# A change to a kernel

A Trainium2 kernel in Tile. Each change is traced through the code before it is run; then its result is given, and at the end why.

## The inputs

From the reference program:

~~~python
kernel_name = 'mk_prb_d1_jaxref_r4_87b623'
~~~

The reference program's inputs, by name, type and shape:

~~~text
L0_attn_x: float32 [16, 512, 256]
L0_attn_Wq: float32 [256, 256]
L0_attn_bq: float32 [256]
L0_attn_Wk: float32 [256, 256]
L0_attn_bk: float32 [256]
L0_attn_Wv: float32 [256, 256]
L0_attn_bv: float32 [256]
L0_attn_Wo: float32 [256, 256]
L0_attn_bo: float32 [256]
L0_ffn_gate_w: float32 [8, 256]
L0_ffn_beta: float32 [8]
L0_ffn_gate_proj_w: float32 [8, 256, 512]
L0_ffn_up_proj_w: float32 [8, 256, 512]
L0_ffn_down_proj_w: float32 [8, 512, 256]
L0_ffn_shared_gate_w: float32 [1, 256, 512]
L0_ffn_shared_up_w: float32 [1, 256, 512]
L0_ffn_shared_down_w: float32 [1, 512, 256]
~~~

## The kernel

This version passes the check below.

~~~python
from contextlib import ExitStack, nullcontext
import concourse.bass as bass
import concourse.tile as tile
from concourse import mybir
from concourse.bass import ts
from concourse.masks import make_identity
from concourse._compat import with_exitstack
FP = mybir.dt.float32
I32 = mybir.dt.int32
AF = mybir.ActivationFunctionType
ALU = mybir.AluOpType
AX = mybir.AxisListType
B, S, D = 16, 512, 256
NH, DK = 16, 16
DA = DK + 1
E, M = 8, 512
P = 128
NT = S // P
TT = B * NT
KC = D // P
MC = M // P
Q = 32
NU = S // Q
WIN = P + Q
QD = 4
NB = 2 * TT + E - 1
SCALE = 1.0 / DK**0.5
MASKED = -10000.0
FAR = -1.0e30
EVERY = 1.0e-9
EPS = 1.0e-5
LOW = -3.0e38
FAINT = -9000.0
TINY = 1.0e-30
@with_exitstack
def block_kernel(ctx: ExitStack, tc: tile.TileContext, a: dict, out: bass.AP):
    nc = tc.nc
    PSUM = bass.MemoryType.PSUM
    const = ctx.enter_context(tc.tile_pool(name="const", bufs=1))
    one = ctx.enter_context(tc.tile_pool(name="one", bufs=1))
    two = ctx.enter_context(tc.tile_pool(name="two", bufs=2))
    three = ctx.enter_context(tc.tile_pool(name="three", bufs=3))
    four = ctx.enter_context(tc.tile_pool(name="four", bufs=4))
    six = ctx.enter_context(tc.tile_pool(name="six", bufs=6))
    dram = ctx.enter_context(tc.tile_pool(name="dram", bufs=1, space=bass.MemoryType.DRAM))
    ps_a = ctx.enter_context(tc.tile_pool(name="ps_a", bufs=5, space=PSUM))
    ps_b = ctx.enter_context(tc.tile_pool(name="ps_b", bufs=2, space=PSUM))
    ps_c = ctx.enter_context(tc.tile_pool(name="ps_c", bufs=1, space=PSUM))
    def bank_a():
        return ps_a.tile([P, 512], FP, tag="a", name="a")
    def bank_b():
        return ps_b.tile([P, 512], FP, tag="b", name="b")
    def bank_c():
        return ps_c.tile([P, 512], FP, tag="c", name="c")
    xn_d = dram.tile([TT * P + P // 2, D], FP, tag="xn_d", name="xn_d")
    xT_d = dram.tile([B, P, KC, S], FP, tag="xT_d", name="xT_d")
    v_d = dram.tile([B, S, D], FP, tag="v_d", name="v_d")
    acc_d = dram.tile([TT * P, D], FP, tag="acc_d", name="acc_d")
    y_d = dram.tile([2 * TT * P + P, D], FP, tag="y_d", name="y_d")
    by_tile = lambda d, b: d[b * S : (b + 1) * S].rearrange("(t p) d -> p t d", p=P)
    PART = KC * M
    def part_tile(i, name):
        return two.tile([P, PART], FP, tag=f"part{i}", name=name)
    NG = 3
    def load_x(bs):
        got = {}
        for i, b in enumerate(bs):
            x_in = part_tile(i, "x_in").rearrange("p (t d) -> p t d", d=D)
            nc.sync.dma_start(out=x_in, in_=a["x"][b].rearrange("(t p) d -> p t d", p=P))
            got[b] = x_in
        return got
    def load(name, shape, src):
        t = const.tile(shape, FP, tag=name, name=name)
        nc.sync.dma_start(out=t, in_=src)
        return t
    x_first = part_tile(0, "x_in").rearrange("p (t d) -> p t d", d=D)
    for t in range(NT):
        nc.sync.dma_start(out=x_first[:, t], in_=a["x"][0, ts(t, P)])
    wq = load("wq", [P, KC, D], a["wq"].rearrange("(c p) n -> p c n", p=P))
    bq = load("bq", [P, 2], a["bq"])
    wk_by = part_tile(0, "wk_by").rearrange("p (k c s n) -> p k c s n", k=KC, c=2, s=2)
    nc.sync.dma_start(
        out=wk_by.rearrange("p k c s n -> p k (c s n)"),
        in_=a["wk"].rearrange("(k p) j n -> p k (j n)", p=P),
    )
    bk_by = load("bk_by", [P, 4], a["bk"])
    NV = NH * DA + E
    wv_by = part_tile(1, "wv_by")[:, : KC * NV].rearrange("p (c n) -> p c n", c=KC)
    nc.sync.dma_start(out=wv_by, in_=a["wv"].rearrange("(c p) n -> p c n", p=P))
    bv_by = part_tile(2, "bv_by")[:, : NH * DA]
    nc.sync.dma_start(out=bv_by, in_=a["bv"].partition_broadcast(P))
    def by_chunk(t, i):
        return t.rearrange("p (c n) -> p c n", c=KC if i < 2 else MC)
    wg, wu, wd = (
        by_chunk(const.tile([P, PART], FP, tag=f"shared{i}", name=f"shared{i}"), i)
        for i in range(3)
    )
    for t, name in ((wg, "sg"), (wu, "su"), (wd, "sd")):
        nc.sync.dma_start(out=t, in_=a[name][0].rearrange("(c p) m -> p c m", p=P))
    bo = load("bo", [P, D], a["bo"].partition_broadcast(P))
    wo = load("wo", [P, KC, D], a["wo"].rearrange("(c p) n -> p c n", p=P))
    beta = load("beta", [P, E], a["beta"].partition_broadcast(P))
    ident = const.tile([P, P], FP, tag="ident", name="ident")
    make_identity(nc, ident)
    ones = const.tile([P, P], FP, tag="ones", name="ones")
    nc.gpsimd.memset(ones, 1.0)
    masked = const.tile([P, 1], FP, tag="masked", name="masked")
    nc.gpsimd.memset(masked, MASKED)
    window = const.tile([P, WIN], FP, tag="window", name="window")
    nc.gpsimd.memset(window, 0.0)
    for g in range(QD):
        rows = window[ts(g, Q)]
        nc.gpsimd.affine_select(
            out=rows, in_=rows, compare_op=ALU.is_ge, fill=FAR,
            base=0, pattern=[[1, WIN]], channel_multiplier=-1,
        )
        nc.gpsimd.affine_select(
            out=rows, in_=rows, compare_op=ALU.is_ge, fill=FAR,
            base=P, pattern=[[-1, WIN]], channel_multiplier=1,
        )
    earlier = const.tile([P, P], FP, tag="earlier", name="earlier")
    nc.gpsimd.memset(earlier, 1.0)
    nc.gpsimd.affine_select(
        out=earlier, in_=earlier, compare_op=ALU.is_gt, fill=0.0,
        base=0, pattern=[[1, P]], channel_multiplier=-1,
    )
    def count(name, pattern, n, by=0, base=0):
        t = const.tile([P, n], FP, tag=name, name=name)
        nc.gpsimd.iota(
            t, pattern=pattern, base=base, channel_multiplier=by,
            allow_small_or_imprecise_dtypes=True,
        )
        return t
    lane = count("lane", [[1, P]], P)
    block_no = count("block_no", [[1, NB]], NB)
    result_no = count("result_no", [[1, 2], [2 * P, TT]], 2 * TT, by=2, base=1)
    result_no = result_no.rearrange("p (k t) -> p k t", k=2)
    unused_no = count("unused_no", [[1, 1]], 1, by=1, base=1 + 2 * TT * P)
    last_first = count("last_first", [[-1, E]], E, base=E)
    wv = const.tile([P, KC, D + E], FP, tag="wv", name="wv")
    bv = const.tile([P, D], FP, tag="bv", name="bv")
    def by_group(to, by):
        for c in range(2):
            nc.gpsimd.tensor_copy(
                to.rearrange("p (g c s d) -> p c s g d", c=2, s=2, d=DK)[:, c],
                by.rearrange("p (c s g e) -> p c s g e", c=2, s=2, e=DA)[:, c, :, :, :DK],
            )
    for kc in range(KC):
        by_group(wv[:, kc, :D], wv_by[:, kc, : NH * DA])
    nc.gpsimd.tensor_copy(wv[:, :, D:], wv_by[:, :, NH * DA :])
    by_group(bv, bv_by)
    wk = const.tile([P, KC, 2, P], FP, tag="wk", name="wk")
    nc.gpsimd.tensor_tensor(wk, wk_by[:, :, :, 0], wk_by[:, :, :, 1], ALU.add)
    bk = const.tile([P, 2], FP, tag="bk", name="bk")
    nc.gpsimd.tensor_tensor(bk, bk_by[:, 0::2], bk_by[:, 1::2], ALU.add)
    logits = const.tile([P, TT, E], FP, tag="logits", name="logits")
    def add_bias(t):
        nc.gpsimd.tensor_tensor(t, t, bo.unsqueeze(1).to_broadcast([P, NT, D]), ALU.add)
    def norm(xs, first=None):
        n = len(xs) * NT
        st = two.tile([P, NG * NT, 6], FP, tag="st", name="st")
        mv = two.tile([P, NG * NT, 2], FP, tag="mv", name="mv")
        for i, x_sb in enumerate(xs.values()):
            for t in range(NT):
                nc.vector.bn_stats(st[:, i * NT + t], x_sb[:, t])
                if t % 2:
                    yield
        for i in range(n):
            nc.vector.bn_aggr(mv[:, i], st[:, i])
        yield
        small = lambda name: two.tile([P, NG * NT], FP, tag=name, name=name)[:, :n]
        var, root, rstd, yy = small("var"), small("root"), small("rstd"), small("yy")
        nc.vector.tensor_scalar_add(var, mv[:, :n, 1], EPS)
        nc.scalar.activation(root, var, AF.Sqrt)
        yield
        nc.vector.reciprocal(rstd, root)
        nc.vector.tensor_mul(yy, rstd, rstd)
        nc.vector.tensor_mul(yy, yy, var)
        nc.vector.tensor_scalar(yy, yy, -0.5, 1.5, ALU.mult, ALU.add)
        nc.vector.tensor_mul(rstd, rstd, yy)
        yield
        for i, (b, x_sb) in enumerate(xs.items()):
            xn = two.tile([P, NT, D], FP, tag="xn", name="xn")
            for t in range(NT):
                j = i * NT + t
                nc.vector.tensor_scalar(
                    xn[:, t], x_sb[:, t], mv[:, j, 0:1], rstd[:, j : j + 1],
                    ALU.subtract, ALU.mult,
                )
                if t % 2:
                    yield
            nc.sync.dma_start(out=by_tile(xn_d, b), in_=xn)
            if not first:
                add_bias(x_sb)
            tag = "xT" if first else "hr"
            xT = two.tile([P, KC, S], FP, tag=tag, name="xT_new")
            for c in range(KC):
                tp = bank_a()
                for t in range(NT):
                    nc.tensor.transpose(tp[:, ts(t, P)], xn[:, t, ts(c, P)], ident)
                nc.scalar.copy(xT[:, c], tp)
            if first:
                first(xT)
            nc.sync.dma_start(out=xT_d[b], in_=xT)
            yield
            v = four.tile([P, NT, D], FP, tag="acc", name="v_new")
            for t in range(NT):
                pv = bank_b()
                for c in range(KC):
                    nc.tensor.matmul(
                        pv[:, : D + E], lhsT=xT[:, c, ts(t, P)], rhs=wv[:, c],
                        start=c == 0, stop=c == KC - 1,
                    )
                nc.vector.tensor_tensor(v[:, t], pv[:, :D], bv, ALU.add)
                nc.scalar.copy(logits[:, b * NT + t], pv[:, D : D + E])
                if t % 2:
                    yield
            nc.sync.dma_start(out=v_d[b].rearrange("(t p) n -> p t n", p=P), in_=v)
            if first:
                load_values(ws[b])
                first_xT[b] = xT
            lane_sums(v)
            yield
            if not first:
                sum_values(b)
                nc.sync.dma_start(out=by_tile(acc_d, b), in_=x_sb)
                begun.add(b)
            normed.add(b)
    vall = const.tile([P, B, KC], FP, tag="vall", name="vall")
    vsum = one.tile([P, D], FP, tag="vsum", name="vsum")
    def lane_sums(v):
        nc.gpsimd.tensor_tensor(vsum, v[:, 0], v[:, 1], ALU.add)
        for t in range(2, NT):
            nc.gpsimd.tensor_tensor(vsum, vsum, v[:, t], ALU.add)
    def sum_values(b):
        pall = bank_b()
        for c in range(KC):
            rows = one.tile([P, 2, QD, DK], FP, tag=f"vsum{c}", name="vsum_c")
            nc.gpsimd.tensor_copy(
                rows, vsum.rearrange("p (g c s d) -> p c s g d", c=2, s=2, d=DK)[:, c]
            )
            nc.tensor.matmul(
                pall[:, c : c + 1], lhsT=rows.rearrange("p s g d -> p (s g d)"),
                rhs=ones[:, 0:1], start=True, stop=True,
            )
        nc.scalar.mul(vall[:, b], pall[:, :KC], EVERY)
    normed, begun, first_xT = set(), set(), {}
    def norms():
        groups = [range(b, min(b + NG, B)) for b in range(1, B, NG)]
        ahead = load_x(groups[0])
        for i in range(len(groups)):
            xs = ahead
            if i + 1 < len(groups):
                ahead = load_x(groups[i + 1])
            yield from norm(xs)
    slots = const.tile([P, TT, 2], I32, tag="slots", name="slots")
    prob = const.tile([P, 2, TT], FP, tag="prob", name="prob")
    expert = const.tile([P, NB], I32, tag="expert", name="expert")
    source = const.tile([P, NB], I32, tag="source", name="source")
    target = const.tile([P, NB], I32, tag="target", name="target")
    no_token = one.tile([P // 2, D], FP, tag="no_token", name="no_token")
    nc.gpsimd.memset(no_token, 0.0)
    nc.sync.dma_start(out=xn_d[TT * P :], in_=no_token)
    def wide(t):
        return t.unsqueeze(2).to_broadcast([P, TT, E])
    def every(t):
        return t.unsqueeze(1).to_broadcast([P, TT, E])
    def route():
        n = TT * E
        area = part_tile(0, "r_a").rearrange("p (k t e) -> p k t e", k=2, e=E)
        hots = part_tile(1, "r_b").rearrange("p (k t e) -> p k t e", k=2, e=E)
        sums = part_tile(2, "r_c")
        flat, per = sums[:, :n], sums[:, n:]
        places = part_tile(0, "r_d")
        upto, place = places[:, :n], places[:, n:]
        done = part_tile(1, "r_e")[:, : NB * (E - 1)].rearrange("p (b e) -> p b e", e=E - 1)
        small = part_tile(2, "r_f")[:, :n].rearrange("p (a k t) -> p a k t", a=4, k=2)
        score, work = area[:, 0], area[:, 1]
        nc.vector.tensor_tensor(score, logits, every(beta), ALU.add)
        pick = []
        chosen = small[:, 0]
        best = one.tile([P, TT], FP, tag="r_best", name="r_best")
        for k in range(2):
            nc.vector.tensor_reduce(best, score, AX.X, ALU.max)
            nc.vector.tensor_tensor(work, score, wide(best), ALU.is_equal)
            yield
            nc.vector.tensor_tensor(work, work, every(last_first), ALU.mult)
            nc.vector.tensor_reduce(best, work, AX.X, ALU.max)
            hot = hots[:, k]
            nc.vector.tensor_tensor(hot, every(last_first), wide(best), ALU.is_equal)
            yield
            nc.vector.tensor_tensor(work, hot, logits, ALU.mult)
            nc.vector.tensor_reduce(chosen[:, k], work, AX.X, ALU.add)
            if k == 0:
                nc.vector.scalar_tensor_tensor(score, hot, LOW, score, ALU.mult, ALU.add)
            pick.append(hot)
            yield
        nc.scalar.activation(prob, chosen, AF.Exp, scale=-1.0)
        nc.vector.tensor_scalar_add(prob, prob, 1.0)
        nc.vector.reciprocal(prob, prob)
        both = flat.rearrange("p (t e) -> p t e", e=E)
        nc.vector.tensor_tensor(both, pick[0], pick[1], ALU.add)
        before, total = bank_a(), bank_a()
        nc.tensor.matmul(before, lhsT=earlier, rhs=flat, start=True, stop=True)
        nc.tensor.matmul(total, lhsT=ones, rhs=flat, start=True, stop=True)
        yield
        nc.vector.tensor_copy(
            per.rearrange("p (e t) -> p t e", e=E), total.rearrange("p (t e) -> p t e", e=E)
        )
        nc.vector.tensor_tensor_scan(
            upto, ones[:, 0:1].to_broadcast([P, E * TT]), per, 0.0, ALU.mult, ALU.add
        )
        by_expert = upto.rearrange("p (e t) -> p e t", e=E)
        ends = one.tile([P, 2, E], FP, tag="r_ends", name="r_ends")
        nc.vector.tensor_copy(ends[:, 0], by_expert[:, :, TT - 1])
        each = one.tile([P, E], FP, tag="r_each", name="r_each")
        nc.vector.tensor_copy(each, ends[:, 0])
        nc.vector.tensor_tensor(each[:, 1:], ends[:, 0, 1:], ends[:, 0, : E - 1], ALU.subtract)
        whole = one.tile([P, E], I32, tag="r_whole", name="r_whole")
        nc.vector.tensor_scalar_add(each, each, float(P - 1))
        nc.vector.tensor_copy(whole, each)
        nc.vector.tensor_scalar(
            whole, whole, 7, 7, ALU.logical_shift_right, ALU.logical_shift_left
        )
        nc.vector.tensor_copy(each, whole)
        nc.vector.tensor_tensor_scan(
            ends[:, 1], ones[:, 0:1].to_broadcast([P, E]), each, 0.0, ALU.mult, ALU.add
        )
        yield
        nc.vector.tensor_tensor(upto, upto, per, ALU.subtract)
        base = by_expert
        nc.vector.tensor_tensor(each[:, 1:], ends[:, 1, : E - 1], ends[:, 0, : E - 1], ALU.subtract)
        nc.vector.tensor_tensor(
            base[:, 1:], base[:, 1:],
            each[:, 1:].unsqueeze(2).to_broadcast([P, E - 1, TT]), ALU.add,
        )
        place = place.rearrange("p (t e) -> p t e", e=E)
        nc.vector.tensor_tensor(
            place, before.rearrange("p (t e) -> p t e", e=E),
            base.rearrange("p e t -> p t e"), ALU.add,
        )
        slot = small[:, 1]
        for k in range(2):
            yield
            nc.vector.tensor_tensor(work, pick[k], place, ALU.mult)
            nc.vector.tensor_reduce(slot[:, k], work, AX.X, ALU.add)
        yield
        nc.vector.tensor_copy(slots, slot.rearrange("p k t -> p t k"))
        part = one.tile([P, 2, TT, 2], I32, tag="r_part", name="r_part")
        nc.vector.tensor_single_scalar(part[:, 0], slots, 7, op=ALU.logical_shift_right)
        nc.vector.tensor_single_scalar(part[:, 1], slots, P - 1, op=ALU.bitwise_and)
        where = small[:, 2:].rearrange("p a k t -> p a (k t)").rearrange(
            "p a (t k) -> p a t k", k=2
        )
        nc.vector.tensor_copy(where, part)
        first = one.tile([P, NB], FP, tag="r_first", name="r_first")
        nc.vector.tensor_scalar_mul(first, block_no, float(P))
        nc.vector.tensor_tensor(
            done, ends[:, 1, : E - 1].unsqueeze(1).to_broadcast([P, NB, E - 1]),
            first.unsqueeze(2).to_broadcast([P, NB, E - 1]), ALU.is_le,
        )
        yield
        nc.vector.tensor_reduce(first, done, AX.X, ALU.add)
        nc.vector.tensor_copy(expert, first)
        yield
        found = bank_b()
        ready = []
        def add_ready():
            for t, k, hot_l, hot_b in ready:
                nc.tensor.matmul(
                    found[:, :NB], lhsT=hot_l, rhs=hot_b,
                    start=t == 0 and k == 0, stop=t == TT - 1 and k == 1,
                )
            ready.clear()
        for t in range(TT):
            pairs_of = []
            for k in range(2):
                hot_l = six.tile([P, P], FP, tag="hot_l", name="hot_l")
                nc.vector.tensor_scalar(
                    hot_l, lane, where[:, 1, t, k : k + 1], None, ALU.is_equal
                )
                hot_b = six.tile([P, NB], FP, tag="hot_b", name="hot_b")
                nc.vector.tensor_scalar(
                    hot_b, block_no, where[:, 0, t, k : k + 1], result_no[:, k, t : t + 1],
                    ALU.is_equal, ALU.mult,
                )
                pairs_of.append((t, k, hot_l, hot_b))
            add_ready()
            ready.extend(pairs_of)
            if t % 2:
                yield
        add_ready()
        unused = first
        nc.vector.tensor_scalar(
            unused, found[:, :NB], 0.0, unused_no, ALU.is_equal, ALU.mult
        )
        nc.vector.tensor_tensor(unused, unused, found[:, :NB], ALU.add)
        nc.vector.tensor_scalar_add(unused, unused, -1.0)
        nc.vector.tensor_copy(target, unused)
        nc.vector.tensor_single_scalar(source, target, 1, op=ALU.logical_shift_right)
    STEP_BLOCKS = (range(0, 5), range(5, 8), range(8, 11), range(11, 14), range(14, NU))
    STEPS = 2 * len(STEP_BLOCKS)
    SEEN = WIN // Q
    ORDER = [*range(0, NU, SEEN), *(k for k in range(NU) if k % SEEN)]
    HALF = QD * DK
    spreads = [const.tile([P, NU, QD, Q], FP, tag=f"spread{c}", name="spread") for c in range(2)]
    for t in spreads:
        nc.gpsimd.memset(t, 0.0)
    spread_v = [const.tile([P, NU, HALF], FP, tag=f"values{s}", name="spread_v") for s in range(2)]
    for t in spread_v:
        nc.gpsimd.memset(t, 0.0)
    def spread(w, c):
        for s in range(2):
            for g in range(QD):
                rows = slice(HALF * s + DK * g, HALF * s + DK * (g + 1))
                nc.sync.dma_start(
                    out=spreads[c][rows, :, g],
                    in_=w["qT"][rows, c].rearrange("p (u q) -> p u q", q=Q),
                )
    def spread_values(w, c):
        for s in range(2):
            for g in range(QD):
                nc.gpsimd.tensor_copy(
                    spread_v[s][ts(g, Q), :, ts(g, DK)], w["v"][ts(g, Q), :, 2 * c + s]
                )
    ws = {b: {"b": b} for b in range(B)}
    def project_queries(w, xT):
        qT = w["qT"] = one.tile([P, 2, S], FP, tag="qT", name="qT")
        for i in range(2):
            pp = bank_a()
            for c in range(KC):
                nc.tensor.matmul(
                    pp, lhsT=wq[:, c, ts(i, P)], rhs=xT[:, c], start=c == 0, stop=c == KC - 1
                )
            nc.vector.tensor_scalar_add(qT[:, i], pp, bq[:, i : i + 1])
    def project_keys(w, xT):
        kT = w["kT"] = two.tile([P, 2, S], FP, tag="kT", name="kT")
        for i in range(2):
            pp = bank_a()
            for c in range(KC):
                nc.tensor.matmul(
                    pp, lhsT=wk[:, c, i],
                    rhs=xT[:, c], start=c == 0, stop=c == KC - 1,
                )
            nc.scalar.activation(kT[:, i], pp, AF.Identity, bias=bk[:, i : i + 1])
    def load_values(w):
        w["v"] = one.tile([P, NU, 4, DK], FP, tag="v", name="v")
        for g in range(QD):
            nc.sync.dma_start(
                out=w["v"][ts(g, Q)],
                in_=v_d[w["b"]].rearrange("(u k) (g i d) -> k u g i d", k=Q, g=QD, i=4)[:, :, g],
            )
    maxima = const.tile([P, B, 4, NU], FP, tag="maxima", name="maxima")
    def weigh(w, group, u, ps, to):
        least = maxima[:, w["b"], group, u : u + 1]
        n = to.shape[1]
        nc.vector.tensor_tensor_reduce(
            out=to, in0=ps, in1=window[:, WIN - n :], scale=-SCALE,
            scalar=-MASKED, op0=ALU.add, op1=ALU.min, accum_out=least,
        )
        nc.scalar.activation(
            to, to, AF.Exp, bias=least, scale=-1.0,
            accum_out=w["den"][:, u, group % 2 : group % 2 + 1],
        )
    def keys_of(u):
        return max(0, Q * u - P), Q * (u + 1)
    def score(w, group, u, ps):
        c, s = group // 2, group % 2
        rows = slice(HALF * s, HALF * (s + 1))
        f, e = keys_of(u)
        nc.tensor.matmul(
            ps, lhsT=spreads[c][rows, u].rearrange("p g q -> p (g q)"),
            rhs=w["kT"][rows, c, f:e], start=True, stop=True,
        )
    def new_sums():
        return two.tile([P, NU, 2], FP, tag="den", name="den")
    def scores(w, c, r):
        ps = [bank_a() for s in range(2)]
        if r == 0:
            w["den"] = new_sums()
        pr = [four.tile([P, 512], FP, tag="probs", name="probs") for s in range(2)]
        spans, at = [], 0
        for u in STEP_BLOCKS[r]:
            f, e = keys_of(u)
            spans.append((u, slice(at, at + e - f)))
            at += e - f
        for u, span in spans:
            for s in range(2):
                score(w, 2 * c + s, u, ps[s][:, span])
        for s in range(2):
            for u, span in spans:
                weigh(w, 2 * c + s, u, ps[s][:, span], pr[s][:, span])
        return pr
    TURNED = WIN * (NU - 1) + Q
    def turn(r, pr, pT):
        def moved(t, at, pattern):
            return bass.AP(tensor=t.tensor, offset=t.offset + at, ap=[t.ap[0], *pattern])
        at = 0
        blocks = STEP_BLOCKS[r]
        if blocks[0] < SEEN - 1:
            for u in blocks:
                n = u + 1
                nc.vector.transpose(
                    moved(pT, Q * u, [[P, n], [1, Q]]), moved(pr, at, [[Q, n], [1, Q]])
                )
                at += Q * n
        else:
            n, first = len(blocks), blocks[0] - SEEN + 1
            nc.vector.transpose(
                moved(pT, Q * blocks[0] + P * first, [[WIN, n], [P, SEEN], [1, Q]]),
                moved(pr, 0, [[WIN, n], [Q, SEEN], [1, Q]]),
            )
    def values(av, turned, ks):
        for k in ks:
            n = Q * min(SEEN, NU - k)
            for s in range(2):
                nc.tensor.matmul(
                    av[HALF * s : HALF * (s + 1), Q * k : Q * k + n], lhsT=spread_v[s][:, k],
                    rhs=turned[s][:, WIN * k : WIN * k + n],
                    start=k == ORDER[0], stop=k == ORDER[-1],
                )
    def invert(den):
        by_rows = one.tile([P, NU, 2], FP, tag="by_rows", name="by_rows")
        for s in range(2):
            for g in range(QD):
                nc.vector.tensor_scalar_max(
                    by_rows[ts(2 * s + g // 2, Q), :, g % 2], den[ts(g, Q), :, s], TINY
                )
        nc.vector.reciprocal(by_rows, by_rows)
        share = four.tile([P, S], FP, tag="probs", name="share")
        nc.vector.transpose(
            share.rearrange("p (u n d) -> p u n d", u=NU, n=2),
            by_rows.unsqueeze(3).to_broadcast([P, NU, 2, DK]),
        )
        return share
    PARTS = 8
    def attention():
        n_chunks, n_steps = 2 * B, len(STEP_BLOCKS)
        turned = [
            const.tile([P, TURNED], FP, tag=f"turned{s}", name="turned") for s in range(2)
        ]
        probs, dens = {}, {}
        for i in range(n_chunks * n_steps + 2):
            j, r = divmod(i, n_steps)
            b, c = min(j // 2, B - 1), j % 2
            w = ws[b] if j < n_chunks else None
            ended = j - 1 if j else None
            if w:
                if r == 1 and c == 0:
                    spread(w, 1)
                probs[i] = scores(w, c, r)
                dens[j] = w["den"]
                if b + 1 < B:
                    behind, n = ws[b + 1], (c - 1) * n_steps + r
                    if n == -2:
                        behind["xT"] = load_turned(b + 1)
                    elif n == 0:
                        project_queries(behind, behind["xT"])
                    elif n == 1:
                        spread(behind, 0)
                        project_keys(behind, behind.pop("xT"))
                    elif n == 2:
                        load_values(behind)
            yield b
            if i - 1 in probs:
                for pr, pT in zip(probs.pop(i - 1), turned):
                    turn((i - 1) % n_steps, pr, pT)
            yield b
            if ended is not None and r == 0:
                av = bank_c()
                if c == 0:
                    ws[ended // 2]["acc"] = load_sums(ended // 2)
            if ended is not None and r == 1:
                w2 = ws[ended // 2]
                if ended % 2 == 0:
                    w2["ctxT"] = one.tile([P, KC, S], FP, tag="ctxT", name="ctxT")
                share = invert(dens.pop(ended))
                nc.vector.tensor_tensor(w2["ctxT"][:, ended % 2], av, share, ALU.mult)
            if w and r == 1:
                spread_values(w, c)
            yield b
            yield b
            if ended is not None and r == 1 and ended % 2:
                output(ended // 2, ws.pop(ended // 2))
            for part in range(4):
                if ended is not None and r == 0:
                    values(av, turned, ORDER[4 * part : 4 * part + 4])
                yield b
    def masked_too():
        unseen = part_tile(2, "unseen")[:, : 2 * S - Q]
        nc.gpsimd.memset(unseen, 0.0)
        for g in range(QD):
            rows = unseen[ts(g, Q)]
            nc.gpsimd.affine_select(
                out=rows, in_=rows, compare_op=ALU.is_ge, fill=1.0,
                base=S - Q, pattern=[[-1, 2 * S - Q]], channel_multiplier=1,
            )
            nc.gpsimd.affine_select(
                out=rows, in_=rows, compare_op=ALU.is_ge, fill=1.0,
                base=P - (S - Q), pattern=[[1, 2 * S - Q]], channel_multiplier=-1,
            )
        def add_block(av, s, u, row, ks):
            turned = four.tile([P, 512], FP, tag="probs", name="row_turned")
            nc.vector.transpose(turned, row)
            for k in ks:
                nc.tensor.matmul(
                    av[HALF * s : HALF * (s + 1), ts(u, Q)], lhsT=spread_v[s][:, k],
                    rhs=turned[:, ts(k, Q)],
                    start=u == 0 and k == ks[0], stop=u == NU - 1 and k == ks[-1],
                )
        for b in range(B):
            w = {"b": b}
            xT = load_turned(b)
            project_queries(w, xT)
            project_keys(w, xT)
            load_values(w)
            ctxT = one.tile([P, KC, S], FP, tag="ctxT", name="ctxT")
            for c in range(2):
                w["den"] = new_sums()
                both = part_tile(0, "both").rearrange("p (k n) -> p k n", k=2)
                av = bank_c()
                spread(w, c)
                spread_values(w, c)
                for s in range(2):
                    group = 2 * c + s
                    for u in range(NU):
                        f, e = keys_of(u)
                        ps = bank_a()
                        score(w, group, u, ps[:, : e - f])
                        row = four.tile([P, 512], FP, tag="probs", name="row")
                        nc.vector.memset(row, 0.0)
                        weigh(w, group, u, ps[:, : e - f], row[:, f:e])
                        add_block(av, s, u, row, range(f // Q, e // Q))
                seen = part_tile(1, "seen")[:, :S]
                nc.scalar.copy(seen, av)
                den = new_sums()
                nc.vector.tensor_copy(den, w["den"])
                nc.vector.tensor_tensor(both[:, 0], seen, invert(w["den"]), ALU.mult)
                av = bank_c()
                for s in range(2):
                    group = 2 * c + s
                    far = one.tile([P, NU], FP, tag="far", name="far")
                    nc.scalar.activation(far, maxima[:, b, group], AF.Exp, bias=masked)
                    for u in range(NU):
                        row = four.tile([P, 512], FP, tag="probs", name="row")
                        at = S - Q - Q * u
                        nc.vector.tensor_scalar_mul(row, unseen[:, at : at + S], far[:, u : u + 1])
                        more = one.tile([P, 1], FP, tag="more", name="more")
                        nc.vector.tensor_reduce(more, row, AX.X, ALU.add)
                        nc.vector.tensor_tensor(
                            den[:, u, s : s + 1], den[:, u, s : s + 1], more, ALU.add
                        )
                        add_block(av, s, u, row, range(NU))
                nc.vector.tensor_tensor(seen, av, seen, ALU.add)
                nc.vector.tensor_tensor(both[:, 1], seen, invert(den), ALU.mult)
                nc.vector.tensor_tensor(ctxT[:, c], both[:, 1], both[:, 0], ALU.subtract)
            acc = four.tile([P, NT, D], FP, tag="acc", name="acc")
            nc.sync.dma_start(out=acc, in_=by_tile(out_rows, b))
            add_context(acc, ctxT)
            nc.sync.dma_start(out=by_tile(out_rows, b), in_=acc)
    def gated(h, pg, pu):
        nc.scalar.activation(h, pg, AF.Tanh, scale=0.5)
        nc.vector.scalar_tensor_tensor(h, h, 1.0, pg, ALU.add, ALU.mult)
        nc.vector.scalar_tensor_tensor(h, h, 0.5, pu, ALU.mult, ALU.mult)
    def gate_up(xT):
        whole = one.tile([P, MC, S], FP, tag="h", name="h")
        h = [whole[:, m] for m in range(MC)]
        for m in range(MC):
            pg, pu = bank_a(), bank_a()
            for wt, ps in ((wg, pg), (wu, pu)):
                for c in range(KC):
                    nc.tensor.matmul(
                        ps, lhsT=wt[:, c, ts(m, P)], rhs=xT[:, c],
                        start=c == 0, stop=c == KC - 1,
                    )
                    if c < KC - 1 or wt is wg:
                        yield
            gated(h[m], pg, pu)
            yield
        return h
    def add_product(acc, t, parts):
        po = bank_b()
        for n, (l, r) in enumerate(parts):
            nc.tensor.matmul(
                po[:, :D], lhsT=l, rhs=r, start=n == 0, stop=n == len(parts) - 1
            )
        nc.vector.tensor_tensor(acc[:, t], po[:, :D], acc[:, t], ALU.add)
    def add_down(acc, h):
        for t0 in range(0, NT, 2):
            order = [(t, m) for m0 in (0, MC - 1) for t in (t0, t0 + 1)
                     for m in range(m0, max(MC - 1, m0 + 1))]
            po = {t0: bank_b(), t0 + 1: bank_b()}
            for n, (t, m) in enumerate(order):
                nc.tensor.matmul(
                    po[t][:, :D], lhsT=h[m][:, ts(t, P)], rhs=wd[:, m],
                    start=m == 0, stop=m == MC - 1,
                )
                if m == MC - 1:
                    nc.vector.tensor_tensor(acc[:, t], po[t][:, :D], acc[:, t], ALU.add)
                if n % 2:
                    yield
    def load_turned(b):
        xT = two.tile([P, KC, S], FP, tag="xT", name="xT")
        nc.sync.dma_start(out=xT, in_=xT_d[b])
        return xT
    parts_of = {b: set() for b in range(B)}
    in_work = set()
    def load_sums(b):
        assert b not in in_work
        in_work.add(b)
        acc = four.tile([P, NT, D], FP, tag="acc", name="acc")
        if b in begun:
            nc.sync.dma_start(out=acc, in_=by_tile(acc_d, b))
        else:
            nc.sync.dma_start(out=acc, in_=by_tile(a["x"].rearrange("b s d -> (b s) d"), b))
            add_bias(acc)
            begun.add(b)
        return acc
    out_rows = out.rearrange("b s d -> (b s) d")
    def store_sums(b, acc, part):
        in_work.remove(b)
        parts_of[b].add(part)
        to = out_rows if len(parts_of[b]) == 3 else acc_d
        nc.sync.dma_start(out=by_tile(to, b), in_=acc)
    def free(b, slots):
        added = PARTS * (b + 1) * STEPS
        return b not in in_work | set(ahead) and (
            "attention" in parts_of[b] or clock[0] + slots < added
        )
    ahead = {}
    def early(b, behind):
        xT = first_xT.pop(b, None) or ahead.pop(b, None) or load_turned(b)
        acc = load_sums(b)
        h = yield from gate_up(xT)
        follow(behind)
        yield from add_down(acc, h)
        store_sums(b, acc, "shared")
    def follow(behind):
        b = behind()
        if b is not None:
            ahead[b] = load_turned(b)
    def add_context(acc, ctxT):
        for t in range(NT):
            add_product(acc, t, [(ctxT[:, c, ts(t, P)], wo[:, c]) for c in range(KC)])
    def output(b, w):
        ctxT, acc = w["ctxT"], w["acc"]
        for c in range(KC):
            nc.scalar.activation(
                ctxT[:, c], ctxT[:, c], AF.Identity, bias=vall[:, b, c : c + 1]
            )
        add_context(acc, ctxT)
        store_sums(b, acc, "attention")
    def experts():
        gathered, turned, weights, hidden, made, sums = {}, {}, {}, {}, {}, {}
        issued = [None]
        def fetch_weights(i, which):
            with tc.issue_after(issued[0].ins) if issued[0] else nullcontext():
                e = nc.sync.value_load(expert[0:1, i : i + 1], min_val=0, max_val=E - 1)
                for j in which:
                    t = by_chunk(part_tile(j, "w"), j)
                    issued[0] = nc.sync.dma_start(
                        out=t,
                        in_=a[("gp", "up", "dp")[j]][bass.ds(e, 1)].rearrange(
                            "o (c p) m -> p (o c) m", p=P
                        ),
                    )
                    weights[i, j] = t
        def gather(i):
            g = three.tile([P, D], FP, tag="xg", name="xg")
            nc.gpsimd.indirect_dma_start(
                out=g, out_offset=None, in_=xn_d,
                in_offset=bass.IndirectOffsetOnAxis(ap=source[:, i : i + 1], axis=0),
            )
            gathered[i] = g
        def turn(i):
            g = gathered.pop(i)
            tp = bank_b()
            for c in range(KC):
                nc.tensor.transpose(tp[:, ts(c, P)], g[:, ts(c, P)], ident)
            gT = two.tile([P, KC, P], FP, tag="xgT", name="xgT")
            nc.scalar.copy(gT.rearrange("p c q -> p (c q)"), tp[:, : KC * P])
            turned[i] = gT
        def half_hidden(i, which, half):
            if i not in hidden:
                hidden[i] = bank_a(), bank_a()
            for m in range(half * MC // 2, (half + 1) * MC // 2):
                for c in range(KC):
                    nc.tensor.matmul(
                        hidden[i][which][:, ts(m, P)],
                        lhsT=weights[i, which][:, c, ts(m, P)], rhs=turned[i][:, c],
                        start=c == 0, stop=c == KC - 1,
                    )
        def gate(i):
            turned.pop(i)
            del weights[i, 0], weights[i, 1]
            h = two.tile([P, KC, S], FP, tag="hr", name="hr")[:, 0]
            gated(h, *hidden.pop(i))
            made[i] = h
        def half_down(i, half):
            if half == 0:
                sums[i] = bank_b()
            po = sums[i]
            for m in range(half * MC // 2, (half + 1) * MC // 2):
                nc.tensor.matmul(
                    po[:, :D], lhsT=made[i][:, ts(m, P)], rhs=weights[i, 2][:, m],
                    start=m == 0, stop=m == MC - 1,
                )
            if half == 1:
                y = three.tile([P, D], FP, tag="y", name="y")
                nc.scalar.copy(y, sums.pop(i)[:, :D])
                nc.gpsimd.indirect_dma_start(
                    out=y_d, out_offset=bass.IndirectOffsetOnAxis(
                        ap=target[:, i : i + 1], axis=0
                    ),
                    in_=y, in_offset=None,
                )
                del made[i], weights[i, 2]
        fetch_weights(0, range(3))
        for i in range(2):
            gather(i)
        turn(0)
        for i in range(NB + 1):
            if i + 2 < NB:
                gather(i + 2)
            if i + 1 < NB:
                fetch_weights(i + 1, range(2))
            if i < NB:
                half_hidden(i, 0, 0)
                yield
                half_hidden(i, 0, 1)
                yield
                half_hidden(i, 1, 0)
                yield
                half_hidden(i, 1, 1)
                gate(i)
                yield
            if i + 1 < NB:
                turn(i + 1)
            if i >= 1:
                half_down(i - 1, 0)
                yield
                half_down(i - 1, 1)
                yield
            if i + 1 < NB:
                fetch_weights(i + 1, [2])
    def endings():
        added = []
        def add():
            b, half, acc, y = added.pop()
            tiles = slice(NT // 2 * half, NT // 2 * (half + 1))
            weight = prob[:, :, b * NT : (b + 1) * NT][:, :, tiles].rearrange("p k t -> p t k")
            nc.gpsimd.tensor_tensor(
                y, y, weight.unsqueeze(3).to_broadcast([P, NT // 2, 2, D]), ALU.mult
            )
            for k in range(2):
                nc.gpsimd.tensor_tensor(acc[:, tiles], acc[:, tiles], y[:, :, k], ALU.add)
            if half:
                store_sums(b, acc, "routed")
        left = set(range(B))
        while left or added:
            ready = [b for b in left if free(b, 20)] if all_routed else []
            if not ready:
                if added:
                    add()
                yield
                continue
            b = min(ready, key=lambda b: ("attention" in parts_of[b], b))
            left.remove(b)
            acc = load_sums(b)
            for half in range(2):
                y = two.tile([P, NT // 2, 2, D], FP, tag="xn", name="y_in")
                r0 = 2 * P * (b * NT + NT // 2 * half)
                nc.sync.dma_start(
                    out=y.rearrange("p t k d -> p t (k d)"),
                    in_=y_d[r0 : r0 + P * NT].rearrange("(t p k) d -> p t (k d)", p=P, k=2),
                )
                yield
                yield
                if added:
                    add()
                added.append((b, half, acc, y))
                yield
                if half == 0:
                    yield
    def background():
        yield from norms()
        yield from route()
    def filling():
        rest = list(range(B))
        def behind():
            if not routed:
                ready = [b for b in rest[:1] if b in normed]
            else:
                ready = [b for b in rest if free(b, 50)]
            return max(ready, key=lambda b: (b > now[0], b)) if routed and ready else (
                ready[0] if ready else None
            )
        while not routed:
            while rest[0] not in normed:
                yield None
            yield from early(rest.pop(0), behind)
        ahead.clear()
        for n, _ in enumerate(experts()):
            if n == NB * 6 - 8:
                follow(behind)
            yield None
        all_routed.append(True)
        while rest:
            b = next(iter(ahead), None)
            if b is None:
                b = behind()
            if b is None:
                yield None
                continue
            rest.remove(b)
            yield from early(b, behind)
    all_routed, now, clock = [], [0], [0]
    def test_maxima():
        top = one.tile([P, 1], FP, tag="top", name="top")
        nc.vector.tensor_reduce(top, maxima.rearrange("p b i u -> p (b i u)"), AX.X, ALU.max)
        row = bank_b()
        nc.tensor.transpose(row[:1, :P], top, ident)
        nc.vector.tensor_reduce(top[:1], row[:1, :P], AX.X, ALU.max)
        nc.vector.tensor_single_scalar(top[:1], top[:1], -FAINT, op=ALU.is_ge)
        again = one.tile([1, 1], I32, tag="again", name="again")
        nc.vector.tensor_copy(again, top[:1])
        return again
    def first_projections(xT):
        project_queries(ws[0], xT)
        spread(ws[0], 0)
        project_keys(ws[0], xT)
    for _ in norm({0: x_first}, first_projections):
        pass
    routed = []
    behind, fill, ends = background(), filling(), endings()
    slots_in_all = PARTS * (B * STEPS + 2)
    pace, owed = (NB * 6 + B * 24) / (slots_in_all - 4), 0.0
    for n, now[0] in enumerate(attention()):
        clock[0] = n
        if not routed and n % 8 in (0, 2, 4, 6, 7):
            if next(behind, routed) is routed:
                routed.append(True)
        owed += pace
        while owed >= 1:
            owed -= 1
            next(fill, None)
        next(ends, None)
        if n == 8:
            sum_values(0)
        if n == PARTS * (B * STEPS + 1):
            again = test_maxima()
    for _ in fill:
        pass
    for _ in ends:
        pass
    with tc.If(nc.values_load(again, min_val=0, max_val=1) > 0):
        masked_too()
def _laid_out(i):
    import numpy as np
    f = np.float32
    heads = lambda w: np.asarray(w).T.reshape(D, NH, DK)
    wk = np.zeros((D, 2, 2, 4, 2, DK), f)
    bk = np.zeros((2, 2, 4, 2, DK), f)
    k_w = heads(i["L0_attn_Wk"]).reshape(D, 2, 4, 2, DK)
    k_b = np.asarray(i["L0_attn_bk"]).reshape(2, 4, 2, DK)
    for s in range(2):
        wk[:, :, s, :, s] = k_w[:, :, :, s]
        bk[:, s, :, s] = k_b[:, :, s]
    wv = np.zeros((D, NH, DA), f)
    wv[:, :, :DK] = heads(i["L0_attn_Wv"])
    bv = np.ones((NH, DA), f)
    bv[:, :DK] = np.asarray(i["L0_attn_bv"]).reshape(NH, DK)
    return {
        "x": i["L0_attn_x"],
        "wq": np.asarray(i["L0_attn_Wq"]).T,
        "bq": np.asarray(i["L0_attn_bq"]).reshape(2, P).T,
        "wk": wk.reshape(D, 4, P),
        "bk": bk.reshape(4, P).T,
        "wv": np.concatenate(
            [wv.reshape(D, NH * DA), np.asarray(i["L0_ffn_gate_w"]).T], axis=1
        ),
        "bv": bv.reshape(NH * DA),
        "wo": np.asarray(i["L0_attn_Wo"]).T,
        "bo": i["L0_attn_bo"],
        "beta": i["L0_ffn_beta"],
        "gp": i["L0_ffn_gate_proj_w"],
        "up": i["L0_ffn_up_proj_w"],
        "dp": i["L0_ffn_down_proj_w"],
        "sg": i["L0_ffn_shared_gate_w"],
        "su": i["L0_ffn_shared_up_w"],
        "sd": i["L0_ffn_shared_down_w"],
    }
def kernel(**inputs):
    import numpy as np
    import concourse.bacc as bacc
    from concourse.bass_utils import run_bass_kernel_spmd
    nc = bacc.Bacc("TRN2", target_bir_lowering=False, num_devices=1)
    arrays, args = {}, {}
    for name, value in _laid_out(inputs).items():
        v = np.ascontiguousarray(value)
        arrays[f"in_{name}"] = v
        args[name] = nc.dram_tensor(
            f"in_{name}", v.shape, mybir.dt.from_np(v.dtype), kind="ExternalInput"
        ).ap()
    out = nc.dram_tensor("out_0", (B, S, D), FP, kind="ExternalOutput").ap()
    with tile.TileContext(nc) as tc:
        block_kernel(tc, args, out)
    r = run_bass_kernel_spmd(nc, [arrays], core_ids=[0])
    return r.results[0]["out_0"]
~~~

## The check

Each version is built for the chip and then run in the instruction-level simulator with its race detector on. The run must end, and the outputs must be finite and agree with the reference within bounds. A version can fail by a data race, a semaphore race, a deadlock, NaN or inf, wrong values, a read of memory that it has not written, or a refusal by the build. The simulator fills memory that was never written with NaN and refuses most reads of bytes that still belong to an earlier tile. Tile gives a tile its slot at its first write; tiles of one tag take their slots in the order in which the code first writes them, while other ready work may be reordered; a deadlock over slots is found when the kernel is built.

## Change 1, to the kernel above

~~~diff
--- before.py
+++ after.py
@@ -545,6 +545,9 @@
             b, c = min(j // 2, B - 1), j % 2
             w = ws[b] if j < n_chunks else None
             ended = j - 1 if j else None
+            if ended is not None and r == 1:
+                av = bank_c()
+                values(av, turned, ORDER)
             if w:
                 if r == 1 and c == 0:
                     spread(w, 1)
@@ -566,10 +569,8 @@
                 for pr, pT in zip(probs.pop(i - 1), turned):
                     turn((i - 1) % n_steps, pr, pT)
             yield b
-            if ended is not None and r == 0:
-                av = bank_c()
-                if c == 0:
-                    ws[ended // 2]["acc"] = load_sums(ended // 2)
+            if ended is not None and r == 0 and c == 0:
+                ws[ended // 2]["acc"] = load_sums(ended // 2)
             if ended is not None and r == 1:
                 w2 = ws[ended // 2]
                 if ended % 2 == 0:
@@ -580,12 +581,12 @@
                 spread_values(w, c)
             yield b
             yield b
+            yield b
             if ended is not None and r == 1 and ended % 2:
                 output(ended // 2, ws.pop(ended // 2))
-            for part in range(4):
-                if ended is not None and r == 0:
-                    values(av, turned, ORDER[4 * part : 4 * part + 4])
+            for _ in range(PARTS - 5):
                 yield b
+            yield b
     def masked_too():
         unseen = part_tile(2, "unseen")[:, : 2 * S - Q]
         nc.gpsimd.memset(unseen, 0.0)
@@ -848,12 +849,23 @@
         def add():
             b, half, acc, y = added.pop()
             tiles = slice(NT // 2 * half, NT // 2 * (half + 1))
-            weight = prob[:, :, b * NT : (b + 1) * NT][:, :, tiles].rearrange("p k t -> p t k")
-            nc.gpsimd.tensor_tensor(
-                y, y, weight.unsqueeze(3).to_broadcast([P, NT // 2, 2, D]), ALU.mult
-            )
-            for k in range(2):
-                nc.gpsimd.tensor_tensor(acc[:, tiles], acc[:, tiles], y[:, :, k], ALU.add)
+            weight = prob[:, :, b * NT : (b + 1) * NT][:, :, tiles]
+            if half:
+                for t in range(NT // 2):
+                    for k in range(2):
+                        nc.vector.scalar_tensor_tensor(
+                            acc[:, NT // 2 + t], y[:, t, k], weight[:, k, t : t + 1],
+                            acc[:, NT // 2 + t], ALU.mult, ALU.add,
+                        )
+            else:
+                nc.gpsimd.tensor_tensor(
+                    y, y,
+                    weight.rearrange("p k t -> p t k").unsqueeze(3).to_broadcast(
+                        [P, NT // 2, 2, D]
+                    ), ALU.mult,
+                )
+                for k in range(2):
+                    nc.gpsimd.tensor_tensor(acc[:, tiles], acc[:, tiles], y[:, :, k], ALU.add)
             if half:
                 store_sums(b, acc, "routed")
         left = set(range(B))
@@ -864,7 +876,9 @@
                     add()
                 yield
                 continue
-            b = min(ready, key=lambda b: ("attention" in parts_of[b], b))
+            b = min(
+                ready, key=lambda b: ("shared" in parts_of[b], "attention" in parts_of[b], b)
+            )
             left.remove(b)
             acc = load_sums(b)
             for half in range(2):
~~~

### Trace

1. The diff, hunk by hunk.
 - Hunk 1: at `r == 1`, before `scores`, `av = bank_c()` and `values(av, turned, ORDER)`; touches PSUM tag `c` (one buffer), `turned`, `spread_v`.
 - Hunk 2: `bank_c()` leaves the `r == 0` branch; `load_sums` keeps its condition `r == 0 and c == 0`.
 - Hunk 3: one more `yield b` before `output`; the four-part loop becomes `range(PARTS - 5)` yields; one more `yield b` follows it. Touches the slot count per step.
 - Hunk 4: `add()` for `half` uses four `nc.vector.scalar_tensor_tensor` into `acc[:, NT // 2 + t]`; the other half stays on gpsimd.
 - Hunk 5: the choice among `ready` has a new leading key, `"shared" in parts_of[b]`.

2. Hunk 1, `turned`. Is the buffer overwritten before its new reader? `n_steps` is 5. The probabilities of chunk j-1, r=4 are turned at i=5j, in that step's `turn`. The new `values` is at i=5j+1, ahead of that step's `turn((i - 1) % n_steps, ...)`, which is the first write for chunk j. For j=1: turns at i=1..5, values at i=6, overwrite later in i=6. For j=16: turns at 76..80, values at 81. For the last chunk: turns at 156..160, values at i=161, where j=32, r=1, `ended`=31 and `w` is None. Program order gives Tile read-after-write and then write-after-read, so this closes.

3. `spread_v`. `spread_values(w, c)` for chunk j is issued at i=5j+1, after the new `values` of chunk j-1 in the same step. The reader therefore still sees chunk j-1. This closes too.

4. `av`, PSUM tag `c`, one bank. The tile is first written by `values` at i=5j+1 and last read by the DVE multiply with `share` later in that step; the next is first written at 5j+6. The accumulation group is unchanged: `start=k == ORDER[0]` is k=0, whose columns are 0 to 159, and `stop` is at `ORDER[-1]`. The two `s` halves start at partitions 0 and 64, so they lie in different quadrants; the Trainium skill's PSUM page says that clearing of written bits goes by bank and quadrant. No new overlap appears, and no slot cycle: the reader depends on `invert`, not on a later bank.

5. Hunk 4 operands. `weight` is [P, 2, 2] from `prob`; `weight[:, k, t : t + 1]` is [P, 1] fp32 in SBUF, `y[:, t, k]` is [P, 256], and `acc[:, 2 + t]` is [P, 256]. All are SBUF and start at partition 0, legal for VectorE. Each of four updates reads and writes the same row elementwise, and Tile orders them. The arithmetic is the same weighted sum. For `half` = 0 the old form stands. Closed.

6. Hunk 5. `min` over a tuple of two booleans and an integer is well defined. `store_sums` sends to `out_rows` only when the third part has been added, in whatever order, so a changed choice leaves the sum intact.

7. Hunk 3, count of yields. Before: one after `scores`, one after `turn`, two before `output`, four in the loop: 8, which is `PARTS`. After: one after `scores`, one after `turn`, three before `output`, then `range(3)` gives three, then one outside the loop: 1 + 1 + 3 + 3 + 1 = 9. `PARTS = 8` is not altered. With 162 steps the generator gives 1458 slots in place of 1296.

8. What depends on the count? First `free`: `added = PARTS * (b + 1) * STEPS` is 80(b+1), while attention now calls `load_sums(b)` at i=10(b+1), about slot 90(b+1). The test therefore refuses earlier than needed, and the assert on `in_work` is not provoked by it. For b=0 the limit is 80 and the real load is near 91. Conservative, closed. The pace is (135*6 + 16*24)/1292, about 0.92 fill steps per slot, unchanged per slot; the 24-odd steps of `early` still fit in 50 slots.

9. `if n == 8: sum_values(0)`: `vsum` was filled before the loop, and the background's schedule goes by `n`, with the same six calls up to n=8. The first `output` is later still, so `vall[:, 0]` is written beforehand. Closed.

10. `if n == PARTS * (B * STEPS + 1): again = test_maxima()`. The constant is 8 * 161 = 1288. Before, slot 1288 was the first yield of step 161, after all 160 score steps. Now 1288 = 9 * 143 + 1, so the generator stands at the second yield of step 143. Step 143 has j=28, r=3, so b=14, c=0. Which maxima exist by then?

11. `maxima` is `const.tile([P, B, 4, NU], ...)`. Its only writer is `weigh`, through `accum_out=least` at `maxima[:, w["b"], group, u : u + 1]`; no memset or DMA touches it. By step 143, batches 0 to 13 are complete; for batch 14, groups 0 and 1 have blocks u from `STEP_BLOCKS[0..3]`, that is 0 to 13. Unwritten: batch 14 groups 0 and 1 at u=14, 15; batch 14 groups 2 and 3 entirely; all 64 columns of batch 15.

12. `test_maxima` reads the whole tile: `nc.vector.tensor_reduce(top, maxima.rearrange("p b i u -> p (b i u)"), AX.X, ALU.max)`. Could reordering save it, by placing this read after the missing `weigh` writes? The read is recorded before steps 144 to 159 and so are the dependencies: those writes overlap it and must follow it as write-after-read. On every schedule the reduce takes 4 + 32 + 64 = 100 columns of each partition that nobody has written, which the simulator holds as NaN.

13. Weighing. Moving `values`, the DVE update and the new key all close. The ninth yield shifts the fixed trigger of `test_maxima` by about 18 steps, and its reduce reads `maxima` columns before their first write. This is certain on every schedule. The forecast is a read of never-written memory; the NaN that comes with it is the same event.

Verdict before the run: it reads memory that it has not written, or goes out of bounds (chance of passing: 4 in 100).

### Result

The version read memory that it had not written, or went out of bounds.

~~~text
RuntimeError: Attempt to read data for sbuf tensor maxima_198 (id: 46) accessed memory that's partially uninitialized
~~~

## Trying a fix

Steps 7, 10, 11 and 12 of the trace found this fault: `maxima_198` is the `maxima` tile, read too early by `test_maxima`. The ninth `yield b` per attention step is the fault; the `PARTS - 5` loop already completes eight, so the yield after it has to go.

~~~diff
--- before.py
+++ after.py
@@ -587,5 +587,4 @@
             for _ in range(PARTS - 5):
                 yield b
-            yield b
     def masked_too():
         unseen = part_tile(2, "unseen")[:, : 2 * S - Q]
~~~

Five yields before `output` and three after make 8, so slot 1288 is again the first yield of step 161, after every `weigh`. The moved `values`, later `output`, VectorE update and new key stay. What remains is a hidden fault in the order in which `endings` and `filling` claim batches or `acc` slots; at most four such tiles are in work, so a pass is likely. Chance of passing: 89 in 100.

The patched version passed the check.

The run confirms that eight yields per step bring the read of `maxima` behind its writes; the patched version was not run on a chip. The patch cures the fault and gives up only the surplus last slot of each step. The moved `values`, the later `output`, the VectorE update and the new key stay; they passed together, and none was tested alone. The forecast's worry about `acc` slots did not come true on these inputs.

## Why change 1 failed

What protected these lines was an agreement between two places: a step took as many slots as `PARTS` says, so a trigger at a fixed `n` fell behind all 160 score steps. The rule comes from the code's slot arithmetic, together with the check's rule on unwritten memory.

On a chip. `again` would depend on leftover bytes and ignore the missing rows of batches 14 and 15, so `masked_too` could be skipped when needed. Not run.

The trace in hindsight. Steps 7 and 10 to 12 decided it, and they hold. Recounted: 162 × 9 = 1458 slots against 162 × 8 = 1296, and 161 − 143 = 18 steps early.

The patched version keeps the moved `values`, the VectorE update in `add` and the new key, so the conclusions of steps 2 to 6 are borne out in the simulator only. The result leaves open whether NaN would have travelled on, because the read itself was refused.

To carry over. When a change alters how often a generator yields per step, recount the yields against the constant (`PARTS` here) used by a trigger fixed to a slot number. Then check that what such a trigger reads is fully written by then.
